# A change to a kernel

A Trainium2 kernel in Tile. Each change is traced through the code before it is run; then its result is given, and at the end why.

## The inputs

From the reference program:

~~~python
kernel_name = 'mk_adj_resnorm_d2_adj_768_a76b01'
~~~

The reference program's inputs, by name, type and shape:

~~~text
x: float32 [128, 64, 768]
adj: bool [128, 64, 64]
L0_gnn_W: float32 [12, 768, 64]
L0_gnn_b: float32 [64]
L0_gnn_w_src: float32 [12, 64, 1]
L0_gnn_w_dst: float32 [12, 64, 1]
L0_gnn_H_w: float32 [768, 768]
L0_gnn_H_b: float32 [768]
L1_gnn_Wq: float32 [768, 768]
L1_gnn_bq: float32 [768]
L1_gnn_Wk: float32 [768, 768]
L1_gnn_bk: float32 [768]
L1_gnn_Wv: float32 [768, 768]
L1_gnn_bv: float32 [768]
L1_gnn_Wf: float32 [768, 768]
L1_gnn_bf: float32 [768]
~~~

## The kernel

This version passes the check below.

~~~python
import math
from contextlib import ExitStack
import concourse.bass as bass
import concourse.tile as tile
from concourse import mybir
from concourse._compat import with_exitstack
from concourse.masks import make_identity
F32 = mybir.dt.float32
U8 = mybir.dt.uint8
AF = mybir.ActivationFunctionType
ALU = mybir.AluOpType
AX = mybir.AxisListType
PSUM = bass.MemoryType.PSUM
DRAM = bass.MemoryType.DRAM
P = 128
N = 64
D = 768
KC = D // P
KH = KC // 2
HALF = D // 2
H0, E0 = 12, 64
H1, E1 = 6, 128
BANK = 512
EP = E0 + 2
LEAKY = 0.2
EPS = 1e-5
NEG = -float(2**60)
X11, X12, X21, X22, S1, S2, S3, S4 = range(8)
W11, W21, W22, T1, T2, T3, N4 = range(7)
PLACES = {X11: 0, X12: 1, X22: 2, S1: 3, S2: 4, S3: 5, S4: 6}
TURNS = (
    ("P1", 0, X11, W11),
    ("P6", 1, S2, T2),
    ("P5", 2, S1, T1),
    ("P2", 0, X12, W21),
    ("P7", 1, S3, T3),
    ("P3", 2, S4, W22),
    ("P4", 1, X22, N4),
)
class Beat:
    def __init__(self):
        self.lines = []
        self.soon = []
        self.due = None
    def start(self, line, after=0):
        self.lines.append([after, line])
    def product(self, emit, then):
        emit()
        self.tick()
        self.due = then
    def tick(self):
        due, self.due = self.due, None
        soon, self.soon = self.soon, []
        if due:
            due()
        for work in soon:
            work()
        for line in list(self.lines):
            if line[0] > 0:
                line[0] -= 1
                continue
            wait = next(line[1], None)
            if wait is None:
                self.lines.remove(line)
            else:
                line[0] = wait - 1
    def until(self, there):
        while not there():
            self.tick()
    def drain(self):
        while self.due or self.soon or self.lines:
            self.tick()
@with_exitstack
def two_layers(
    ctx: ExitStack,
    tc: tile.TileContext,
    x: bass.AP,
    xT: bass.AP,
    adj: bass.AP,
    w0: bass.AP,
    b0: bass.AP,
    w_src: bass.AP,
    w_dst: bass.AP,
    h_w: bass.AP,
    h_b: bass.AP,
    wq: bass.AP,
    bq: bass.AP,
    wk: bass.AP,
    bk: bass.AP,
    wv: bass.AP,
    bv: bass.AP,
    wf: bass.AP,
    bf: bass.AP,
    out: bass.AP,
):
    nc = tc.nc
    n_tiles = x.shape[0] // P
    n_quads = n_tiles // 4
    n_pairs = n_tiles // 2
    beat = Beat()
    const = ctx.enter_context(tc.tile_pool(name="const", bufs=1))
    wpool = ctx.enter_context(tc.tile_pool(name="weights", bufs=3))
    dram = ctx.enter_context(tc.tile_pool(name="dram", bufs=1, space=DRAM))
    dense = ctx.enter_context(tc.tile_pool(name="dense", bufs=4, space=PSUM))
    tiny = ctx.enter_context(tc.tile_pool(name="tiny", bufs=3))
    def sb(pool, shape, tag, name, bufs=None, dtype=F32):
        return pool.tile(shape, dtype, tag=tag, name=name, bufs=bufs)
    ident = const.tile([P, P], F32, name="ident")
    make_identity(nc, ident)
    power = const.tile([P, 1], F32, name="power")
    nc.vector.memset(power, -0.5)
    three = const.tile([P, 1], F32, name="three")
    nc.vector.memset(three, 3.0)
    bv_sb = const.tile([P, KC], F32, name="bv_sb")
    bq_sb = const.tile([P, H1], F32, name="bq_sb")
    bk_sb = const.tile([P, H1], F32, name="bk_sb")
    def prepared(w, name, queue, engine):
        t = sb(wpool, [P, 7, KH, HALF], "w", name)
        blocks = w.rearrange("(k c p) (m n) -> k m p c n", k=2, p=P, m=2)
        for at, k, m in ((W11, 0, 0), (W21, 1, 0), (W22, 1, 1), (T3, 0, 1)):
            queue.dma_start(t[:, at], blocks[k, m])
        yield t
        engine.tensor_tensor(t[:, T1], t[:, T3], t[:, W11], ALU.subtract)
        yield 1
        engine.tensor_tensor(t[:, T2], t[:, W22], t[:, T1], ALU.subtract)
        yield 1
        engine.tensor_tensor(t[:, T3], t[:, W22], t[:, T3], ALU.subtract)
        engine.tensor_tensor(t[:, N4], t[:, W21], t[:, T2], ALU.subtract)
    def at_once(steps):
        t = next(steps)
        for _ in steps:
            pass
        return t
    def heads(ap, n):
        return ap.rearrange("p (h e) -> p h e", h=n)
    def over_heads(ap, n):
        return ap.unsqueeze(1).to_broadcast([P, n, ap.shape[1]])
    def per_head(ap, k):
        return ap.unsqueeze(2).to_broadcast([P, ap.shape[1], k])
    def row(w, name, pool):
        t = pool.tile([P, w.shape[0]], F32, name=name)
        nc.sync.dma_start(t, w.partition_broadcast(P))
        return t
    def sums_of_tokens(engine, s, b11, b12, b21, b22):
        engine.tensor_tensor(s[:, 0], b21, b22, ALU.add)
        engine.tensor_tensor(s[:, 1], s[:, 0], b11, ALU.subtract)
        yield 1
        engine.tensor_tensor(s[:, 2], b11, b21, ALU.subtract)
        engine.tensor_tensor(s[:, 3], b12, s[:, 1], ALU.subtract)
    def by_token(name, blocks, w, reads):
        sums = [sb(dense, [P, BANK], "dense", f"{name}{i}") for i in range(3)]
        begun = set()
        for what, to, xb, wb in TURNS:
            ps = sums[to][:, 0:HALF]
            def emit():
                for c in range(KH):
                    nc.tensor.matmul(
                        ps,
                        lhsT=blocks[xb][:, c, :],
                        rhs=w[:, wb, c, :],
                        start=(c == 0 and to not in begun),
                        stop=(c == KH - 1),
                        skip_group_check=True,
                    )
            read = reads[what]
            beat.product(emit, lambda read=read, ps=ps: read(ps))
            begun.add(to)
    def variance_to_scale(y, eps, name):
        stats = tiny.tile([P, 2, nc.vector.BN_STATS_DIM], F32, tag="stats", name=f"st_{name}")
        for i in range(2):
            nc.vector.bn_stats(stats[:, i, :], y[:, i * HALF : (i + 1) * HALF])
        mv = tiny.tile([P, nc.vector.BN_AGGR_DIM], F32, tag="mv", name=f"mv_{name}")
        nc.vector.bn_aggr(mv, stats.rearrange("p a b -> p (a b)"))
        rs = tiny.tile([P, 2], F32, tag="rs", name=f"rs_{name}")
        nc.vector.tensor_scalar(rs[:, 0:1], mv[:, 1:2], eps, None, ALU.add)
        nc.vector.tensor_scalar(rs[:, 1:2], mv[:, 0:1], -1.0, None, ALU.mult)
        yield rs
        nc.gpsimd.tensor_tensor(rs[:, 0:1], rs[:, 0:1], power, ALU.pow)
        nc.gpsimd.tensor_tensor(rs[:, 1:2], rs[:, 1:2], rs[:, 0:1], ALU.mult)
    x1_there = [dram.tile([P, D], F32, name=f"x1_there_{t}") for t in range(n_tiles)]
    v_there = [dram.tile([P, D], F32, name=f"v_there_{t}") for t in range(n_tiles)]
    ops_there = [dram.tile([P, 2, 7 * KH, P], F32, name=f"ops_there_{q}") for q in range(n_quads)]
    ready = {}
    def phase_a(pa, ps_a, dst_pool):
        w0_sb = at_once(prepared(w0, "w0_sb", nc.scalar, nc.vector))
        def load_xT(p):
            t = sb(pa, [P, KC, 2, P], "xT", f"xT_{p}", 1)
            nc.sync.dma_start(t, xT[:, p])
            return [t[:, 0:KH, 0], t[:, KH:KC, 0], t[:, 0:KH, 1], t[:, KH:KC, 1]]
        def x_blocks(p):
            b = load_xT(p)
            s = sb(pa, [P, 4, KH, P], "sx", f"sx_{p}", 1)
            yield 3
            yield from sums_of_tokens(nc.gpsimd, s, *b)
            blocks[p] = b + [s[:, i] for i in range(4)]
        blocks = {}
        beat.start(x_blocks(0))
        w_dst_sb = row(w_dst, "w_dst_sb", pa)
        w_src_sb = row(w_src, "w_src_sb", pa)
        b0_sb = row(b0, "b0_sb", pa)
        h_b_sb = row(h_b, "h_b_sb", pa)
        h_w_line = prepared(h_w, "h_w_sb", nc.scalar, nc.vector)
        h_w_sb = next(h_w_line)
        nc.sync.dma_start(bv_sb, bv.rearrange("(c p) -> p c", p=P))
        nc.sync.dma_start(bq_sb, bq.rearrange("(c p) -> p c", p=P))
        nc.sync.dma_start(bk_sb, bk.rearrange("(c p) -> p c", p=P))
        wv_line = prepared(wv, "wv_sb", nc.scalar, nc.vector)
        wv_sb = next(wv_line)
        beat.start(h_w_line, 4)
        beat.start(wv_line, 11)
        def tmp(name):
            return sb(pa, [P, D], "tmp", name, 8)
        def part(name):
            return sb(pa, [P, HALF], "part", name, 8)
        def tiles_of(p):
            return 4 * (p // 2) + p % 2, 4 * (p // 2) + p % 2 + 2
        def hidden(p, A, B):
            for S in (A, B):
                t = S["t"]
                S["h"] = sb(pa, [P, H0, EP], "h", f"h_{t}", 3)
                S["th"] = tmp(f"th_{t}")
                nc.gpsimd.memset(S["h"][:, :, E0 : E0 + 1], 1.0)
            u = {}
            def h_of(S, m):
                return S["h"][:, 6 * m : 6 * m + 6, 0:E0]
            def th_of(S, m):
                return heads(S["th"][:, m * HALF : (m + 1) * HALF], 6)
            def half_done(S, m):
                beat.soon.append(lambda: nc.scalar.activation(th_of(S, m), h_of(S, m), AF.Tanh))
            def p1(ps):
                u[1] = part(f"h1_{p}")
                nc.scalar.copy(u[1], ps)
            def p6(ps):
                u[2] = part(f"h2_{p}")
                nc.vector.tensor_tensor(u[2], u[1], ps, ALU.add)
            def p2(ps):
                nc.scalar.copy(h_of(A, 0), heads(ps, 6))
                nc.scalar.activation(th_of(A, 0), heads(ps, 6), AF.Tanh)
            def p5(ps):
                u[3] = part(f"h3_{p}")
                nc.vector.tensor_tensor(u[3], u[1], ps, ALU.add)
            def p7(ps):
                nc.vector.tensor_tensor(h_of(B, 1), heads(u[3], 6), heads(ps, 6), ALU.add)
                half_done(B, 1)
            def p4(ps):
                nc.vector.tensor_tensor(h_of(B, 0), heads(u[1], 6), heads(ps, 6), ALU.add)
                half_done(B, 0)
                beat.start(attend(B), 2)
            def p3(ps):
                nc.vector.tensor_tensor(h_of(A, 1), heads(u[2], 6), heads(ps, 6), ALU.add)
                half_done(A, 1)
                beat.start(attend(A), 1)
            by_token(f"h_{p}_", blocks[p], w0_sb, dict(P1=p1, P2=p2, P3=p3, P4=p4, P5=p5, P6=p6, P7=p7))
        def gate(p, A, B):
            for S in (A, B):
                t = S["t"]
                S["g"] = sb(pa, [P, D], "gate", f"g_{t}", 2)
                S["x"] = sb(pa, [P, D], "x", f"x_{t}", 2)
                nc.sync.dma_start(S["x"], x[t * P : (t + 1) * P, :])
            u = {}
            def g_of(S, m):
                return S["g"][:, m * HALF : (m + 1) * HALF]
            def done(S):
                g = S["g"]
                def steps():
                    nc.scalar.activation(g, g, AF.Tanh, scale=0.5)
                    yield 1
                    S["xg"] = tmp(f"xg_{S['t']}")
                    nc.scalar.activation(S["xg"], g, AF.Identity, bias=three, scale=-1.0)
                    yield 1
                    nc.gpsimd.tensor_tensor(S["xg"], S["xg"], S["x"], ALU.mult)
                beat.start(steps(), 0)
            def p1(ps):
                u[1] = part(f"g1_{p}")
                nc.vector.tensor_tensor(u[1], h_b_sb[:, HALF:D], ps, ALU.add)
                u[4] = part(f"g4_{p}")
                nc.vector.tensor_tensor(u[4], h_b_sb[:, 0:HALF], ps, ALU.add)
            def p6(ps):
                u[2] = part(f"g2_{p}")
                nc.vector.tensor_tensor(u[2], u[1], ps, ALU.add)
            def p2(ps):
                nc.vector.tensor_tensor(g_of(A, 0), h_b_sb[:, 0:HALF], ps, ALU.add)
            def p5(ps):
                u[3] = part(f"g3_{p}")
                nc.vector.tensor_tensor(u[3], u[1], ps, ALU.add)
            def p7(ps):
                nc.vector.tensor_tensor(g_of(B, 1), u[3], ps, ALU.add)
            def p4(ps):
                nc.vector.tensor_tensor(g_of(B, 0), u[4], ps, ALU.add)
                done(B)
            def p3(ps):
                nc.vector.tensor_tensor(g_of(A, 1), u[2], ps, ALU.add)
                done(A)
            by_token(f"g_{p}_", blocks[p], h_w_sb, dict(P1=p1, P2=p2, P3=p3, P4=p4, P5=p5, P6=p6, P7=p7))
        def value(p):
            A, B = tiles_of(p)
            u = {}
            def kept(t, m, name):
                r = part(name)
                to = v_there[t][:, m * HALF : (m + 1) * HALF]
                beat.soon.append(lambda: nc.sync.dma_start(to, r))
                return r
            def p1(ps):
                u[1] = part(f"v1_{p}")
                nc.scalar.copy(u[1], ps)
            def p6(ps):
                u[2] = part(f"v2_{p}")
                nc.vector.tensor_tensor(u[2], u[1], ps, ALU.add)
            def p2(ps):
                nc.scalar.copy(kept(A, 0, f"v11_{p}"), ps)
            def p5(ps):
                u[3] = part(f"v3_{p}")
                nc.vector.tensor_tensor(u[3], u[1], ps, ALU.add)
            def p7(ps):
                nc.vector.tensor_tensor(kept(B, 1, f"v22_{p}"), u[3], ps, ALU.add)
            def p4(ps):
                nc.vector.tensor_tensor(kept(B, 0, f"v21_{p}"), u[1], ps, ALU.add)
            def p3(ps):
                nc.vector.tensor_tensor(kept(A, 1, f"v12_{p}"), u[2], ps, ALU.add)
            by_token(f"v_{p}_", x1_blocks.pop(p), wv_sb, dict(P1=p1, P2=p2, P3=p3, P4=p4, P5=p5, P6=p6, P7=p7))
        def attend(S):
            t, h, th = S["t"], S["h"], S["th"]
            bias, src, top, low = S["aside"]
            bc = tmp(f"bc_{t}")
            nc.gpsimd.tensor_tensor(bc, th, w_dst_sb, ALU.mult)
            yield 1
            dst = tiny.tile([P, H0], F32, tag="dst", name=f"dst_{t}")
            nc.vector.tensor_reduce(dst, heads(bc, H0), AX.X, ALU.add)
            yield 1
            there = sb(dst_pool, [P, H0], "dst", f"there_{t}", 4)
            nc.sync.dma_start(there, dst)
            for b in range(2):
                rows = slice(b * N, (b + 1) * N)
                nc.sync.dma_start(
                    bc[rows, :],
                    there[rows, :].rearrange("j h -> (j h)").partition_broadcast(N),
                )
            nc.gpsimd.tensor_tensor(th, th, w_src_sb, ALU.mult)
            yield 1
            nc.vector.tensor_scalar(bias, S["a8"], 1.0, -NEG, ALU.subtract, ALU.mult)
            yield 1
            nc.vector.tensor_reduce(src, heads(th, H0), AX.X, ALU.add)
            yield 1
            d = tmp(f"d_{t}")
            dh = heads(d, H0)
            nc.vector.tensor_tensor(
                dh, bc.rearrange("p (j h) -> p h j", h=H0), over_heads(bias, H0), ALU.add
            )
            yield 1
            m = tiny.tile([P, 3, H0], F32, tag="m0", name=f"m0_{t}")
            nc.vector.tensor_reduce(m[:, 0], dh, AX.X, ALU.max)
            nc.vector.tensor_tensor(m[:, 1], m[:, 0], src, ALU.add)
            nc.vector.tensor_tensor(top, m[:, 0], src, ALU.add)
            nc.vector.scalar_tensor_tensor(m[:, 1], top, LEAKY, m[:, 1], ALU.mult, ALU.max)
            nc.vector.tensor_tensor(m[:, 2], src, m[:, 1], ALU.subtract)
            nc.vector.scalar_tensor_tensor(low, src, LEAKY, m[:, 1], ALU.mult, ALU.subtract)
            nc.gpsimd.tensor_tensor(
                h[:, :, 0:E0], h[:, :, 0:E0], over_heads(b0_sb, H0), ALU.add
            )
            yield 1
            e = tmp(f"e_{t}")
            nc.vector.scalar_tensor_tensor(heads(e, H0), dh, LEAKY, per_head(low, N), ALU.mult, ALU.add)
            def exps(first):
                for hd in range(first, first + 4):
                    nc.scalar.activation(dh[:, hd], dh[:, hd], AF.Exp, bias=m[:, 2, hd : hd + 1])
            exps(0)
            yield 1
            exps(4)
            nc.scalar.activation(e, e, AF.Exp)
            hx = sb(pa, [P, 6, EP], "hx", f"hx_{t}", 2)
            hp = h.rearrange("p (c r) e -> p r c e", r=2)
            nc.sync.dma_start(hx[0:N, :, 0 : E0 + 1], hp[N:P, 0, :, 0 : E0 + 1])
            nc.sync.dma_start(hx[N:P, :, 0 : E0 + 1], hp[0:N, 1, :, 0 : E0 + 1])
            yield 1
            exps(8)
            yield 1
            nc.vector.tensor_tensor(d, d, e, ALU.max)
            yield 2
            while held["turn"]:
                yield 1
            sT_ps = turn
            held["turn"] = True
            for c in range(KC):
                nc.tensor.transpose(sT_ps[:, c * P : (c + 1) * P], d[:, c * P : (c + 1) * P], ident)
            yield 1
            sT = tmp(f"sT_{t}")
            nc.scalar.copy(sT, sT_ps[:, 0:D])
            held["turn"] = False
            yield 1
            while held["f"]:
                yield 1
            held["f"] = True
            f_ps = sb(ps_a, [P, 2 * BANK], "f", f"f_ps_{t}", 1)
            for hd in range(H0):
                r = hd % 2
                at = r * BANK + hd // 2 * EP
                for b in range(2):
                    rows = slice(r * N, (r + 1) * N)
                    nc.tensor.matmul(
                        f_ps[b * N : (b + 1) * N, at : at + E0 + 1],
                        lhsT=sT[rows, hd // 2 * P + b * N : hd // 2 * P + (b + 1) * N],
                        rhs=(h[rows, hd, 0 : E0 + 1] if r == b else hx[rows, hd // 2, 0 : E0 + 1]),
                        start=True,
                        stop=True,
                    )
                if hd == 5:
                    yield 1
            yield 1
            f_ps = f_ps.rearrange("p (r n) -> p r n", r=2)[:, :, 0 : 6 * EP]
            f_ps = f_ps.rearrange("p r (c e) -> p r c e", c=6)
            r = tiny.tile([P, 2, 6, 1], F32, tag="r0", name=f"r0_{t}")
            nc.vector.reciprocal(r, f_ps[:, :, :, E0 : E0 + 1])
            f = sb(pa, [P, D], "y", f"f_{t}", 3)
            nc.vector.tensor_tensor(
                f.rearrange("p (c r e) -> p r c e", r=2, c=6),
                f_ps[:, :, :, 0:E0],
                r.to_broadcast([P, 2, 6, E0]),
                ALU.mult,
            )
            held["f"] = False
            e = tmp(f"elu_{t}")
            yield 1
            nc.scalar.activation(e, f, AF.Relu, scale=-1.0)
            nc.scalar.activation(e, e, AF.Exp, scale=-1.0)
            yield 1
            nc.vector.scalar_tensor_tensor(f, e, -1.0, f, ALU.add, ALU.max)
            yield 1
            nc.vector.scalar_tensor_tensor(f, S["g"], 1.0, f, ALU.add, ALU.mult)
            yield 1
            nc.vector.tensor_tensor(f, f, S["xg"], ALU.add)
            yield 1
            scale = variance_to_scale(f, 4.0 * EPS, f"0_{t}")
            rs = next(scale)
            next(scale, None)
            yield 1
            nc.scalar.activation(f, f, AF.Identity, bias=rs[:, 1:2], scale=rs[:, 0:1])
            yield 1
            nc.sync.dma_start(x1_there[t], f)
            while held["turn"]:
                yield 1
            x1T_ps = turn
            held["turn"] = True
            for c in range(KC):
                nc.tensor.transpose(x1T_ps[:, c * P : (c + 1) * P], f[:, c * P : (c + 1) * P], ident)
            yield 1
            p, side = S["p"], S["side"]
            if p not in x1_all:
                x1_all[p] = sb(pa, [P, 8, KH, P], "x1b", f"x1b_{p}", 1)
            xo = x1_all[p]
            nc.scalar.copy(
                xo[:, 2 * side : 2 * side + 2].rearrange("p k c t -> p (k c t)"), x1T_ps[:, 0:D]
            )
            held["turn"] = False
            turned[p] = turned.get(p, 0) + 1
            if turned[p] == 2:
                yield 1
                x1_blocks[p] = [xo[:, i] for i in range(8)]
                yield from sums_of_tokens(nc.gpsimd, xo[:, S1 : S4 + 1], *x1_blocks[p][0:4])
                yield 1
                there = ops_there[p // 2][:, p % 2]
                nc.sync.dma_start(there[:, 0 : 2 * KH], xo[:, 0:2].rearrange("p k c t -> p (k c) t"))
                nc.sync.dma_start(there[:, 2 * KH : 7 * KH], xo[:, 3:8].rearrange("p k c t -> p (k c) t"))
        x1_all, x1_blocks, turned = {}, {}, {}
        turn = ps_a.tile([P, 2 * BANK], F32, name="turn")
        held = {"turn": False, "f": False}
        def masks(p, A, B):
            a8 = sb(pa, [P, 2, N], "a8", f"a8_{p}", 2, U8)
            q, i = p // 2, p % 2
            nc.sync.dma_start(a8, adj[:, q, i : i + 3 : 2, :])
            for i, S in enumerate((A, B)):
                at = D + i * P
                parts = [turn[:, at : at + N]]
                parts += [turn[:, at + N + k * H0 : at + N + (k + 1) * H0] for k in range(3)]
                S["aside"], S["a8"] = parts, a8[:, i]
        for p in range(n_pairs):
            ta, tb = tiles_of(p)
            A = {"t": ta, "p": p, "side": 0}
            B = {"t": tb, "p": p, "side": 1}
            masks(p, A, B)
            beat.until(lambda: p in blocks)
            hidden(p, A, B)
            gate(p, A, B)
            blocks.pop(p)
            if p + 1 < n_pairs:
                beat.start(x_blocks(p + 1), 1)
            if p:
                beat.until(lambda: p - 1 in x1_blocks)
                value(p - 1)
        for name, w in (("wq_sb", wq), ("wk_sb", wk)):
            ready[name] = prepared(w, name, nc.scalar, nc.gpsimd)
            ready[name] = next(ready[name]), beat.start(ready[name], 6)
        beat.until(lambda: n_pairs - 1 in x1_blocks)
        value(n_pairs - 1)
        beat.drain()
    with (
        tc.tile_pool(name="pa", bufs=1) as pa,
        tc.tile_pool(name="ps_a", bufs=1, space=PSUM) as ps_a,
        tc.tile_pool(name="dst_there", bufs=1, space=DRAM) as dst_pool,
        tc.manual_schedule(),
    ):
        phase_a(pa, ps_a, dst_pool)
    def phase_b(pb, ps_b):
        wq_sb, wk_sb = ready["wq_sb"][0], ready["wk_sb"][0]
        wf_sb = at_once(prepared(wf, "wf_sb", nc.scalar, nc.gpsimd))
        bf_sb = row(bf, "bf_sb", pb)
        def last_bias():
            for m, parts in enumerate((((0, W11), (1, W21)), ((0, W11), (0, T1), (1, W22)))):
                ps = sb(dense, [P, BANK], "dense", f"bias_ps_{m}")[:, 0:HALF]
                steps = [(k * KH + c, wb, c) for k, wb in parts for c in range(KH)]
                for i, (at, wb, c) in enumerate(steps):
                    nc.tensor.matmul(
                        ps,
                        lhsT=bv_sb[:, at : at + 1].to_broadcast([P, P]),
                        rhs=wf_sb[:, wb, c, :],
                        start=(i == 0),
                        stop=(i == len(steps) - 1),
                    )
                to = bf_sb[:, m * HALF : (m + 1) * HALF]
                nc.vector.tensor_tensor(to, to, ps, ALU.add)
        def part(name):
            return sb(pb, [P, HALF], "part", name, 8)
        def load_block(q, k):
            t = sb(pb, [P, KH, 2, P], f"ops{k}", f"ops_{q}_{k}", 1)
            at = PLACES[k] * KH
            for i in range(2):
                nc.sync.dma_start(t[:, :, i, :], ops_there[q][:, i, at : at + KH, :])
            return t.rearrange("p c i t -> p c (i t)")
        def load(Q):
            q = Q["q"]
            a8 = sb(pb, [P, 4, N], "a8", f"a8b_{q}", 2, U8)
            nc.sync.dma_start(a8, adj[:, q])
            bias = sb(pb, [P, 4, N], "bias", f"biasb_{q}", 2)
            nc.vector.tensor_scalar(bias, a8, 1.0, -NEG, ALU.subtract, ALU.mult)
            Q["bias"] = bias
            Q["v"] = []
            for i in range(4):
                v = sb(pb, [P, 2, HALF], "v", f"v_{q}_{i}", 4)
                there = v_there[4 * q + i].rearrange("(b j) n -> j b n", b=2)
                for r in range(2):
                    nc.sync.dma_start(v[r * N : (r + 1) * N], there[:, :, r * HALF : (r + 1) * HALF])
                Q["v"].append(v)
        def by_feature(name, blocks, w, f, b_sb, r, then=None):
            sums = [sb(dense, [P, BANK], "dense", f"{name}{i}") for i in range(3)]
            begun = set()
            lo, hi = b_sb[:, f : f + 1], b_sb[:, f + 3 : f + 4]
            T = 2 * P
            u = {}
            def more(i, ps):
                u[i] = part(f"{name}u{i}")[:, 0:T]
                nc.vector.tensor_tensor(u[i], u[1], ps, ALU.add)
            def p1(ps):
                u[1] = part(f"{name}u1")[:, 0:T]
                nc.scalar.copy(u[1], ps)
            def p2(ps):
                nc.scalar.activation(r[:, 0, 0:T], ps, AF.Identity, bias=lo)
            def p7(ps):
                nc.vector.scalar_tensor_tensor(r[:, 1, T : 2 * T], ps, hi, u[3], ALU.add, ALU.add)
            def p4(ps):
                nc.vector.scalar_tensor_tensor(r[:, 0, T : 2 * T], ps, lo, u[1], ALU.add, ALU.add)
            def p3(ps):
                nc.vector.scalar_tensor_tensor(r[:, 1, 0:T], ps, hi, u[2], ALU.add, ALU.add)
            reads = dict(P1=p1, P2=p2, P3=p3, P4=p4, P5=lambda ps: more(3, ps), P6=lambda ps: more(2, ps), P7=p7)
            for what, to, xb, wb in TURNS:
                ps = sums[to][:, 0:T]
                def emit():
                    for c in range(KH):
                        nc.tensor.matmul(
                            ps,
                            lhsT=w[:, wb, c, f * P : (f + 1) * P],
                            rhs=blocks[xb][:, c, :],
                            start=(c == 0 and to not in begun),
                            stop=(c == KH - 1),
                            skip_group_check=True,
                        )
                read = reads[what]
                beat.product(emit, lambda read=read, ps=ps: read(ps))
                begun.add(to)
                if then:
                    then(xb)
        def slab(Q, f, qT, kT):
            q = Q["q"]
            s_ps = sb(ps_b, [P, 4, 2, N], "s", f"s_ps_{q}_{f}", 1)
            for r in range(2):
                for i in range(4):
                    for b in range(2):
                        at = slice(i * P + b * N, i * P + (b + 1) * N)
                        nc.tensor.matmul(
                            s_ps[b * N : (b + 1) * N, i, r, :],
                            lhsT=qT[:, r, at],
                            rhs=kT[:, r, at],
                            start=True,
                            stop=True,
                        )
            yield 1
            s = sb(pb, [P, 4, 2, N], "s", f"s_{q}_{f}", 2)
            s3 = s.rearrange("p i r j -> p (i r) j")
            nc.vector.tensor_tensor(
                s, s_ps, Q["bias"].unsqueeze(2).to_broadcast([P, 4, 2, N]), ALU.add
            )
            m = tiny.tile([P, 8], F32, tag="m1", name=f"m1_{q}_{f}")
            nc.vector.tensor_reduce(m, s3, AX.X, ALU.max)
            yield 1
            nc.vector.tensor_tensor(s3, s3, per_head(m, N), ALU.subtract)
            yield 1
            nc.scalar.activation(s, s, AF.Exp, scale=1.0 / math.sqrt(E1))
            yield 1
            d = tiny.tile([P, 8], F32, tag="d1", name=f"d1_{q}_{f}")
            nc.vector.tensor_reduce(d, s3, AX.X, ALU.add)
            rd = tiny.tile([P, 8], F32, tag="r1", name=f"r1_{q}_{f}")
            nc.vector.reciprocal(rd, d)
            yield 1
            nc.vector.tensor_tensor(s3, s3, per_head(rd, N), ALU.mult)
            yield 1
            sT_ps = sb(ps_b, [P, 4, P], "turned", f"sT1_ps_{q}_{f}", 1)
            for i in range(4):
                nc.tensor.transpose(sT_ps[:, i, :], s[:, i].rearrange("p r j -> p (r j)"), ident)
            yield 1
            sT = sb(pb, [P, 4, P], "sT", f"sT1_{q}_{f}", 2)
            nc.scalar.copy(sT, sT_ps)
            yield 1
            c_ps = sb(ps_b, [P, 2, 4, P], "c", f"c_ps_{q}_{f}", 1)
            for i in range(4):
                for r in range(2):
                    rows = slice(r * N, (r + 1) * N)
                    for b in range(2):
                        nc.tensor.matmul(
                            c_ps[:, r, i, b * N : (b + 1) * N],
                            lhsT=Q["v"][i][rows, b, f * E1 : (f + 1) * E1],
                            rhs=sT[rows, i, b * N : (b + 1) * N],
                            start=True,
                            stop=True,
                        )
            yield 1
            if f == 0:
                Q["c"] = [sb(pb, [P, 2, KH, 2, P], "cT", f"cT_{q}_{i}", 3) for i in range(2)]
            for i in range(2):
                to = Q["c"][i][:, :, f]
                src = c_ps.rearrange("p r (k i) t -> p r i k t", i=2)[:, :, i]
                (nc.scalar.copy if i == 0 else nc.vector.tensor_copy)(to, src)
            if f == 2:
                Q["done"] = True
                if q + 1 < n_quads:
                    load(quads[q + 1])
        def operands(Q, i):
            while not Q.get("done"):
                yield 1
            q, c = Q["q"], Q["c"][i]
            s = sb(pb, [P, 4, KH, P], "sc", f"sc_{q}_{i}", 2)
            b = [c[:, 0, :, 0], c[:, 1, :, 0], c[:, 0, :, 1], c[:, 1, :, 1]]
            yield from sums_of_tokens(nc.vector, s, *b)
            Q["ob", i] = b + [s[:, k] for k in range(4)]
        def rows_of(Q, i):
            q = Q["q"]
            for k in range(2):
                t = 4 * q + 2 * k + i
                y = sb(pb, [P, D], "y", f"y_{t}", 4)
                nc.sync.dma_start(y, x1_there[t])
                Q["y", i, k] = y
            yield 2
            for k in range(2):
                y = Q["y", i, k]
                nc.gpsimd.tensor_tensor(y, y, bf_sb, ALU.add)
                yield 1
        def output(Q, i):
            q = Q["q"]
            ya, yb = Q["y", i, 0], Q["y", i, 1]
            lo, hi = slice(0, HALF), slice(HALF, D)
            u = {}
            name = f"o_{q}_{i}_"
            def with_rows(k, of, y, m):
                def work():
                    u[k] = part(f"{name}{k}")
                    nc.gpsimd.tensor_tensor(u[k], u[of], y[:, m], ALU.add)
                beat.soon.append(work)
            def p1(ps):
                u[1] = part(f"{name}1")
                nc.scalar.copy(u[1], ps)
                with_rows(4, 1, yb, lo)
            def p6(ps):
                u[2] = part(f"{name}2")
                nc.vector.tensor_tensor(u[2], u[1], ps, ALU.add)
                with_rows(5, 2, ya, hi)
            def p2(ps):
                nc.vector.tensor_tensor(ya[:, lo], ya[:, lo], ps, ALU.add)
            def p5(ps):
                u[3] = part(f"{name}3")
                nc.vector.tensor_tensor(u[3], u[1], ps, ALU.add)
                with_rows(6, 3, yb, hi)
            def p7(ps):
                nc.vector.tensor_tensor(yb[:, hi], u[6], ps, ALU.add)
            def p4(ps):
                nc.vector.tensor_tensor(yb[:, lo], u[4], ps, ALU.add)
                beat.start(normed(yb, 4 * q + 2 + i), 0)
            def p3(ps):
                nc.vector.tensor_tensor(ya[:, hi], u[5], ps, ALU.add)
                beat.start(normed(ya, 4 * q + i), 0)
            by_token(name, Q["ob", i], wf_sb, dict(P1=p1, P2=p2, P3=p3, P4=p4, P5=p5, P6=p6, P7=p7))
        def normed(y, t):
            scale = variance_to_scale(y, EPS, f"1_{t}")
            rs = next(scale)
            yield 1
            next(scale, None)
            yield 1
            nc.scalar.activation(y, y, AF.Identity, bias=rs[:, 1:2], scale=rs[:, 0:1])
            yield 1
            nc.sync.dma_start(out[t * P : (t + 1) * P, :], y)
        blocks = {xb: load_block(0, xb) for _, _, xb, _ in TURNS}
        quads = {q: {"q": q} for q in range(n_quads)}
        Q, before = quads[0], None
        load(Q)
        last_bias()
        for q in range(n_quads + 1):
            for f in range(3):
                if q < n_quads:
                    qT = sb(pb, [P, 2, 4 * P], "qT", f"qT_{q}_{f}", 1)
                    by_feature(f"q_{q}_{f}_", blocks, wq_sb, f, bq_sb, qT)
                if f < 2 and before:
                    beat.start(operands(before, f))
                    beat.start(rows_of(before, f))
                if q < n_quads:
                    kT = sb(pb, [P, 2, 4 * P], "kT", f"kT_{q}_{f}", 1)
                    then = None
                    if f == 2 and q + 1 < n_quads:
                        then = lambda xb: blocks.update({xb: load_block(q + 1, xb)})
                    by_feature(f"k_{q}_{f}_", blocks, wk_sb, f, bk_sb, kT, then)
                    beat.start(slab(Q, f, qT, kT), 1)
                if f < 2 and before:
                    beat.until(lambda: ("ob", f) in before)
                    output(before, f)
            before, Q = Q, quads.get(q + 1)
        beat.drain()
    with (
        tc.tile_pool(name="pb", bufs=1) as pb,
        tc.tile_pool(name="ps_b", bufs=1, space=PSUM) as ps_b,
        tc.manual_schedule(),
    ):
        phase_b(pb, ps_b)
def kernel(**inputs):
    import numpy as np
    import concourse.bacc as bacc
    from concourse.bass_utils import run_bass_kernel_spmd
    def of(name, shape=None):
        a = np.asarray(inputs[name])
        return a if shape is None else a.reshape(shape)
    tokens = 128 * 64
    quads = tokens // P // 4
    arrays = {
        "x": of("x", (tokens, D)),
        "xT": of("x", (quads, 2, 2, P, KC, P)).transpose(5, 0, 2, 4, 1, 3).reshape(P, 2 * quads, KC, 2, P),
        "adj": of("adj").reshape(quads, 4, P, N).transpose(2, 0, 1, 3),
        "w0": of("L0_gnn_W").transpose(1, 0, 2).reshape(D, D),
        "b0": of("L0_gnn_b"),
        "w_src": of("L0_gnn_w_src", (D,)),
        "w_dst": of("L0_gnn_w_dst", (D,)),
        "h_w": of("L0_gnn_H_w").T,
        "h_b": of("L0_gnn_H_b"),
        "wq": of("L1_gnn_Wq"),
        "bq": of("L1_gnn_bq"),
        "wk": of("L1_gnn_Wk"),
        "bk": of("L1_gnn_bk"),
        "wv": of("L1_gnn_Wv"),
        "bv": of("L1_gnn_bv"),
        "wf": of("L1_gnn_Wf"),
        "bf": of("L1_gnn_bf"),
    }
    arrays = {f"in_{k}": np.ascontiguousarray(v) for k, v in arrays.items()}
    nc = bacc.Bacc("TRN2", target_bir_lowering=False, num_devices=1)
    args = [
        nc.dram_tensor(k, v.shape, mybir.dt.from_np(v.dtype), kind="ExternalInput").ap()
        for k, v in arrays.items()
    ]
    args.append(nc.dram_tensor("out", (tokens, D), F32, kind="ExternalOutput").ap())
    with tile.TileContext(nc) as tc:
        two_layers(tc, *args)
    r = run_bass_kernel_spmd(nc, [arrays], core_ids=[0])
    return r.results[0]["out"].reshape(128, N, D)
~~~

## The check

Each version is built for the chip and then run in the instruction-level simulator with its race detector on. The run must end, and the outputs must be finite and agree with the reference within bounds. A version can fail by a data race, a semaphore race, a deadlock, NaN or inf, wrong values, a read of memory that it has not written, or a refusal by the build. The simulator fills memory that was never written with NaN and refuses most reads of bytes that still belong to an earlier tile. Tile gives a tile its slot at its first write; tiles of one tag take their slots in the order in which the code first writes them, while other ready work may be reordered; a deadlock over slots is found when the kernel is built.

## Change 1, to the kernel above

~~~diff
--- before.py
+++ after.py
@@ -141,9 +141,10 @@
         t = pool.tile([P, w.shape[0]], F32, name=name)
         nc.sync.dma_start(t, w.partition_broadcast(P))
         return t
-    def sums_of_tokens(engine, s, b11, b12, b21, b22):
-        engine.tensor_tensor(s[:, 0], b21, b22, ALU.add)
-        engine.tensor_tensor(s[:, 1], s[:, 0], b11, ALU.subtract)
+    def sums_of_tokens(engine, s, b11, b12, b21, b22, first=None):
+        first = first or engine
+        first.tensor_tensor(s[:, 0], b21, b22, ALU.add)
+        first.tensor_tensor(s[:, 1], s[:, 0], b11, ALU.subtract)
         yield 1
         engine.tensor_tensor(s[:, 2], b11, b21, ALU.subtract)
         engine.tensor_tensor(s[:, 3], b12, s[:, 1], ALU.subtract)
@@ -244,12 +245,12 @@
                 half_done(B, 1)
             def p4(ps):
                 nc.vector.tensor_tensor(h_of(B, 0), heads(u[1], 6), heads(ps, 6), ALU.add)
-                half_done(B, 0)
-                beat.start(attend(B), 2)
+                nc.scalar.activation(th_of(B, 0), h_of(B, 0), AF.Tanh)
+                beat.start(attend(B), 1)
             def p3(ps):
                 nc.vector.tensor_tensor(h_of(A, 1), heads(u[2], 6), heads(ps, 6), ALU.add)
-                half_done(A, 1)
-                beat.start(attend(A), 1)
+                nc.scalar.activation(th_of(A, 1), h_of(A, 1), AF.Tanh)
+                beat.start(attend(A), 0)
             by_token(f"h_{p}_", blocks[p], w0_sb, dict(P1=p1, P2=p2, P3=p3, P4=p4, P5=p5, P6=p6, P7=p7))
         def gate(p, A, B):
             for S in (A, B):
@@ -455,7 +456,9 @@
             if turned[p] == 2:
                 yield 1
                 x1_blocks[p] = [xo[:, i] for i in range(8)]
-                yield from sums_of_tokens(nc.gpsimd, xo[:, S1 : S4 + 1], *x1_blocks[p][0:4])
+                yield from sums_of_tokens(
+                    nc.gpsimd, xo[:, S1 : S4 + 1], *x1_blocks[p][0:4], first=nc.vector
+                )
                 yield 1
                 there = ops_there[p // 2][:, p % 2]
                 nc.sync.dma_start(there[:, 0 : 2 * KH], xo[:, 0:2].rearrange("p k c t -> p (k c) t"))
~~~

### Trace

1. The diff, in order.
- `sums_of_tokens` gains `first=None`. The writes of `s[:, 0]` and `s[:, 1]` go to `first or engine`; the writes of `s[:, 2]` and `s[:, 3]` stay on `engine`.
- `hidden.p4`: the Tanh of `th_of(B, 0)` is issued inside `p4` instead of through `beat.soon`, and `attend(B)` starts with delay 1, not 2.
- `hidden.p3`: the same for `th_of(A, 1)`, and `attend(A)` starts with delay 0, not 1.
- End of `attend`: the `xo[:, S1 : S4 + 1]` sums pass `first=nc.vector`. The other callers (`x_blocks`, `operands`) pass nothing.

2. Operands of the new vector instructions. `xo` is a `[P, 8, KH, P]` fp32 SBUF tile. `b21` and `b22` are `xo[:, 2]` and `xo[:, 3]`; `s[:, 0]` is `xo[:, 4]` and `s[:, 1]` is `xo[:, 5]`. Each is `[128, 3, 128]`. Both SBUF inputs start at partition 0, so the Trainium skill's two-quadrant hang on VectorE does not arise. `tensor_tensor` with add and subtract is what `operands` already asks of `nc.vector`. `first = first or engine` gives the pool engine to `x_blocks`.

3. Does a second engine break the order inside the sums? `s[:, 1]` is written by vector and read one tick later by `engine.tensor_tensor(s[:, 3], b12, s[:, 1], ALU.subtract)` on the pool engine. That is a cross-engine read of a pool tile, and Tile emits the semaphore from access history; the same holds for the ScalarE copy into `xo` feeding the vector add. No critical section or raw semaphore surrounds it, and that closes the question.

4. Does the tick machinery start `attend(A)` before its data is traced? `product` emits, ticks, and only then stores `due`, so the read of product k runs in the tick of product k+1. Number the hidden products of pair 0 from 0: P1 0, P6 1, P5 2, P2 3, P7 4, P3 5, P4 6. `p3` runs in tick 6 and `p4` in tick 7. In `tick`, due work precedes soon work, which precedes lines, and `list(self.lines)` is taken after `due()`. With delay 0 `attend(A)` therefore begins in tick 6.
Its first line multiplies `th` by `w_dst_sb`. Half 0 of A was written by `p2` in tick 4, and half 1 by the direct activation just above `beat.start`. Had `half_done` been kept, soon work would also have preceded it. Both halves are traced first.

5. `attend(B)` has delay 1: tick 7 lowers it to 0, and it starts in tick 8. Half 1 of `th_B` came from `half_done(B, 1)` in tick 5, half 0 from `p4` in tick 7. The offset between A and B was 7 and 9 before and is 6 and 8 now, still two ticks. The later in-place `h` plus `b0` is at local tick 6, after every Tanh that reads `h`.

6. Local ticks of `attend`: bc 0, dst 1, second product 2, bias 3, src 4, d 5, m 6, e 7, hx 8, max 10, transpose 12, sT 13, matmuls 14 and 15, f 16, elu 17, `g` 19, `xg` 20, scale 21 and 22, x1 transpose 23, copy 24, sums 25 and 26, store 27.
Does A need gate results too early? Gate products are 7 to 13. `done(A)` starts in tick 13 and sets `S["xg"]` in tick 14; B sets it in tick 15. A reads `g` in tick 25 and `xg` in 26; B reads `xg` in 28. Both exist long before, so no key is missing.

7. Does `held` change? A takes `turn` at 12 and frees it at 13; B arrives at A's 14. A frees `f` at 16, when B reaches its 14, and A stands earlier in the line list. The x1 transposes are at A's 23 to 24 and 25 to 26. The two-tick spacing keeps these clear. Across pairs, hidden(1) runs in ticks 20 to 26, so A of pair 1 starts at 26, and from then on the period is 21. The next bias write to `turn[:, 768:832]` falls around A's local 23 to 24, long after `low` was last read at 7. It shares bank 1 with transposes, where Tile serializes different engines on one tensor's bank.

8. Slots of `tmp` (8), first pair: th_A 4–10, th_B 5–12, bc 6–11 and 8–13, d 11–18 and 13–20, e 13–16 and 15–18, xg 14–26 and 15–28, sT 19–21 and 21–23, elu 23–24 and 25–26. Pair 1 adds th at 24 and 25 and bc at 26. At tick 15 the live ones are two d, two e, two xg: six. At tick 26 they are elu_B, two xg, two th, one bc: six. Eight suffice.

9. Slots of `h` (3) look tighter. hidden(1) memsets two tiles before tick 20 while both old ones are read to local 15, ticks 21 and 23. The second memset waits for A's matmuls in tick 21. Do those need a later pool instruction? Their pool work (bc, th, `b0`) was issued by tick 12, and the PE products emitted before them read `blocks` and weights, not `h`. No cycle; the change moves that release earlier, from 22 to 21.

10. Does `value(0)` read sums not yet traced? `x1_blocks[p]` is set in B's local 25, tick 33, with S1 and S2 traced in that same tick. Gate(1) ends in tick 33. `value` emits P1 on X11, its tick 34 traces S3 and S4, then P6 reads S2, P5 S1, P7 S3. A middle pair: B sets it at 74 and gate ends at 75, one tick of slack more. The last pair goes through `beat.until`, with the same P1 tick before S3. All writers precede their readers.

11. `x1b` has one slot. Its next first write is A of pair 1 at local 24, tick 50; value(0) occupies 34 to 40 and the store is in tick 35. `f` (tag `y`, 3), `g` (2), `hx` (2) and `tiny` tags see the same spacing between attends. The vector queue now holds the first two sums, which wait on the ScalarE copy traced a tick or more earlier; that points backward and adds no loop.

12. Weighing. No shape, value or space changes; the arithmetic is the same on another engine. The riskiest new access is the bc product of `attend(A)` in the tick of `p3`, closed by the direct `nc.scalar.activation(th_of(A, 1), h_of(A, 1), AF.Tanh)` before `beat.start(attend(A), 0)`. Next is the pool read of vector-written `s[:, 1]`, which Tile orders. The forecast is a pass, the remaining doubt being a slot cycle not visible in these counts.

Verdict before the run: it passes the check (chance of passing: 91 in 100).

### Result

The version passed the check. It also gave the right result on a Trainium2 chip.

## Why change 1 passed

A near version read memory that it had not written, or went out of bounds:

~~~text
RuntimeError: Attempt to read data for sbuf tensor th_0_277 (id: 23) accessed memory that's partially uninitialized
~~~

From that version to this one:

~~~diff
--- before.py
+++ after.py
@@ -246,9 +246,9 @@
             def p4(ps):
                 nc.vector.tensor_tensor(h_of(B, 0), heads(u[1], 6), heads(ps, 6), ALU.add)
-                half_done(B, 0)
+                nc.scalar.activation(th_of(B, 0), h_of(B, 0), AF.Tanh)
                 beat.start(attend(B), 1)
             def p3(ps):
                 nc.vector.tensor_tensor(h_of(A, 1), heads(u[2], 6), heads(ps, 6), ALU.add)
-                half_done(A, 1)
+                nc.scalar.activation(th_of(A, 1), h_of(A, 1), AF.Tanh)
                 beat.start(attend(A), 0)
             by_token(f"h_{p}_", blocks[p], w0_sb, dict(P1=p1, P2=p2, P3=p3, P4=p4, P5=p5, P6=p6, P7=p7))
~~~

The place most easily broken is the start of `attend(A)`, and the code decides it. `tick` runs `soon, self.soon = self.soon, []` before `due()`, so anything a read appends to `beat.soon` is emitted one tick later. Lines are walked last in the same tick, so delay 0 starts `attend(A)` in the tick of `p3`.

For pair 0, `p3` is read in tick 6 and `attend(A)` then emits `nc.gpsimd.tensor_tensor(bc, th, w_dst_sb, ALU.mult)`. With `half_done(A, 1)` the Tanh of half 1 would come only in tick 7, after that read in program order, so no dependency on it could exist. The near version's message names `th_0_277` as partially uninitialized: half 0, written by `p2`, was there and half 1 was not. The message names no instruction; the bc product is the likely reader. Emitting `nc.scalar.activation(th_of(A, 1), h_of(A, 1), AF.Tanh)` inside `p3` puts the write first, and Tile then orders it.

The starting kernel kept `half_done` safe with `beat.start(attend(A), 1)`: in tick 7 soon work precedes lines. For B, delay 1 gives the same protection in tick 8, so its edit appears unnecessary for this fault; not run alone.

The trace in hindsight. Step 4 decided it, naming the right access and the line that guards it, but not why that line is needed. Its "Had `half_done` been kept, soon work would also have preceded it" is false: the list is swapped before `due()`, so the Tanh would come in tick 7, after the read in tick 6; the near version failed there.

The same slip recurs. Step 5, "`half_done(B, 1)` in tick 5": appended in 5, emitted in 6. Step 8, "th_B 5–12" is 6–12, and pair 1 "th at 24 and 25" is 24 and 26; the counts of six still hold.

The pass settles the doubt about a slot cycle.

To carry over. When a deferred write is kept but its reader's start delay is cut, check whether the deferral queue is swapped before or after the callbacks that fill it, and run the tick by hand to see which is emitted first.
